# A change to a kernel

A Trainium2 kernel in raw Bass. Each change is traced through the code before it is run; then its result is given, and at the end why.

## The inputs

From the reference program:

~~~python
kernel_name = 'mk_adj_resnorm_d2_adj_64_ac3c1c'
~~~

The reference program's inputs, by name, type and shape:

~~~text
x: float32 [4096, 64]
adj: float32 [4096, 4096]
L0_gnn_W1: float32 [64, 64]
L0_gnn_wih1: float32 [192, 64]
L0_gnn_whh1: float32 [192, 64]
L0_gnn_bih1: float32 [192]
L0_gnn_bhh1: float32 [192]
L0_gnn_W2: float32 [64, 64]
L0_gnn_wih2: float32 [192, 64]
L0_gnn_whh2: float32 [192, 64]
L0_gnn_bih2: float32 [192]
L0_gnn_bhh2: float32 [192]
L1_gnn_weight: float32 [64, 64]
L1_gnn_bias: float32 [64]
~~~

## The kernel

This version passes the check below. Parts that the changes do not touch are left out, as marked.

~~~python
from contextlib import ExitStack
import concourse.bass as bass
from concourse import mybir
F32 = mybir.dt.float32
BF16 = mybir.dt.bfloat16
F16 = mybir.dt.float16
U8 = mybir.dt.uint8
U16 = mybir.dt.uint16
I32 = mybir.dt.int32
U32 = mybir.dt.uint32
ALU = mybir.AluOpType
ACT = mybir.ActivationFunctionType
AX_X = mybir.AxisListType.X
P = 128
N = 4096
D = 64
CW = 512
NCH = N // CW
KT = CW // P
NT = N // P
NP = NT // 2
PW = 2 * CW
SLOTS = 8
NEIGH = 100
GUARD = NT // 2
EDGE_BIT = 7
CODE_ZERO = (1 << EDGE_BIT) + GUARD
CODE_SHIFT = 27
EXP_ONE = 1 << 23
EPS = 1e-5
SET_POOL = 12
BLK = KT * CW
GATES, SIG, TT, TANH, NEWH, RELU, NODE, TO_MID = 1, 2, 3, 4, 5, 6, 7, 8
SUM_A, SUM_B, SUM_C, FOLD, TO_BF, COUNT, START = 7, 11, 15, 1, 3, 5, 6
SQUARE, NORM, SPLIT, CENTER = 8, 9, 14, 15
BLOCKS = {0: 0, 2: 1, 4: 2, 6: 3, 8: 4, 10: 5, 12: 6, 13: 7}
EXPANDS = {1: 2, 3: 3, 5: 4, 7: 5, 9: 6, 11: 7}
CHAIN = {2: 3, 6: 2, 10: 1, 12: 0}
CHAIN_FIRST = {7: (0, 3), 8: (0, 2), 9: (0, 1), 10: (0, 0), 11: (1, 3), 12: (1, 2), 13: (1, 1),
               14: (1, 0)}
LAST_ACT = [(7, 0), (7, 1), (7, 2), (7, 3), (7, 4), (7, 6)]
LAST_DVE = [(6, 7), (6, 0), (6, 1), (6, 2), (6, 3), (6, 5), (6, 4), (6, 6), (7, 5), (7, 7)]
LAST_ACT_STEPS, LAST_DVE_STEPS = [13, 15], [1, 2, 4, 6, 8, 10, 12, 13]
AT_RZ, AT_N, AT_W2, AT_WT = 0, 2 * P, 4 * P, 4 * P + D
AT_BI, AT_BH, AT_BN = AT_WT + D, AT_WT + D + 2, AT_WT + D + 4
CONSTS = AT_BN + 2
BY_ACT = 4
def chain_step(j, k):
    return 4 * j + (3 - k) + 1 + (j > 3)
def build(nc, adj_t, x_t, x_pairs, w1, consts, bias, out, h_dram):
    with ExitStack() as ctx:
        def sb(name, shape, dt):
            return ctx.enter_context(nc.sbuf_tensor(name, shape, dt))
        def sem(name):
            return ctx.enter_context(nc.semaphore(name))
# ... lines 56 to 61 left out
        s_mid = sb("s_mid", [P, NT * D], F32)
# ... lines 63 to 65 left out
        run = [sb(f"run{i}", [P, N], U8) for i in range(2)]
        s_bf = sb("s_bf", [P, CW], BF16)
        mx = sb("mx", [P, CW], F32)
        m_high_t = sb("m_high_t", [P, CW], F32)
        m_high = m_high_t[0:D, :]
        t_n = m_high_t[D:P, :]
        rz = sb("rz", [P, CW], F32)
        n_g = sb("n_t", [P, CW], F32)[D:P, :]
        h_c = sb("h_c", [P, CW], F32)
        sq = sb("sq", [P, KT, D], F32)
        x1s = sb("x1s", [P, KT, 2, D], F32)
        x1, sup_f = x1s[:, :, 0, :], x1s[:, :, 1, :]
# ... lines 78 to 83 left out
        const = sb("const", [P, CONSTS], F32)
        w_rz = [const[:, AT_RZ + i * P:AT_RZ + (i + 1) * P] for i in range(2)]
        w_n = [const[:, AT_N + i * P:AT_N + (i + 1) * P] for i in range(2)]
        w_2 = const[:, AT_W2:AT_W2 + D]
        w_t = const[:, AT_WT:AT_WT + D]
        b_i, b_h, b_n = [const[:, at:at + 2] for at in (AT_BI, AT_BH, AT_BN)]
        w_1 = sb("w_1", [P, P], F32)
        b_rz = sb("b_rz", [P, 2], F32)
        ones_f = sb("ones_f", [D, P], F32)
        w_max = sb("w_max", [P, 4], F32)
        unscale = sb("unscale", [P, 1], F32)
        centre_s = sb("centre_s", [P, D], F32)
        w_s = sb("w_s", [D, D], F32)
        bias_b = sb("bias_b", [P, KT, D], F32)
        ident2 = sb("ident2", [P, D], F32)
        to_x1s = sb("to_x1s", [P, 2 * D], F32)
        centre, to_sup = to_x1s[:, 0:D], to_x1s[:, D:2 * D]
        tri = sb("tri", [P, P], BF16)
        code_bias = sb("code_bias", [P, 1], F32)
        m_acc = [ctx.enter_context(nc.psum_tensor(f"m_acc{i}", [P, CW], F32)) for i in range(2)]
        rz_ps, n_ps = [ctx.enter_context(nc.psum_tensor(name, [P, CW], F32))
                       for name in ("rz_ps", "n_ps")]
        node_ps = rz_ps
        out_ps = [ctx.enter_context(nc.psum_tensor(f"out{i}", [P, CW], F32)) for i in range(4)]
        count_ps, spare_ps = out_ps[0:2], out_ps[3]
        end_ps = out_ps + [m_acc[0], m_acc[1], n_ps, rz_ps]
        def block(j, i):
            at = ((NCH - 1 - j) * NCH + NCH - 1 - i) * BLK
            return codes[:, at:at + BLK]
        def edges(c, b, first, n):
            at = (c * NCH + b) * BLK + first * CW
            return codes[:, at:at + n * CW]
        def quads(b, first, n):
            return codes[:, :].bitcast(U16).rearrange(
                "p (c b e) -> p c b e", c=NCH, b=NCH)[:, first:first + n, b, :]
        def tile_edges(c, k, dt):
            at = c * NCH * BLK
            return codes[:, at:at + NCH * BLK].bitcast(dt).rearrange(
                "p (b k i) -> p b k i", b=NCH, k=KT)[:, :, k, :]
        def running(n, dt):
            return run[n % 2][:, :].bitcast(dt).rearrange("p (b i) -> p b i", b=NCH)
        def acc(i):
            return block(0, i).bitcast(F32)
        def acc_part(i, part):
            return acc(i).rearrange("p (t h d) -> p t h d", h=2, d=D)[:, :, part, :]
# ... lines 129 to 132 left out
        def halves(ps):
            return ps[:, :].rearrange("p (k h d) -> p k h d", h=2, d=D)
# ... lines 135 to 138 left out
        s_bf_made, count_done, start_made = sem("s_bf_made"), sem("count_done"), sem("start_made")
        run_made, codes_made = sem("run_made"), sem("codes_made")
        xw_done, xw_copied = sem("xw_done"), sem("xw_copied")
        high_copied, m_ready = sem("high_copied"), sem("m_ready")
        state_in, rz_done, gates_done = sem("state_in"), sem("rz_done"), sem("gates_done")
        rz_made = sem("rz_made")
        t_made, n_made, d_made, h_made = sem("t_made"), sem("n_made"), sem("d_made"), sem("h_made")
        h_stored, node_done, s_mid_made = sem("h_stored"), sem("node_done"), sem("s_mid_made")
        x_c_in, sq_made, sums_of_sq = sem("x_c_in"), sem("sq_made"), sem("sums_of_sq")
# ... lines 148 to 157 left out
        set_pool, set_dve, scale_made = sem("set_pool"), sem("set_dve"), sem("scale_made")
        w_max_made, bound_done = sem("w_max_made"), sem("bound_done")
        w_s_done, w_s_made, to_sup_done = sem("w_s_done"), sem("w_s_made"), sem("to_sup_done")
        to_sup_made = sem("to_sup_made")
        blk = ctx.enter_context(nc.Block())
        @blk.sync
        def _(sp):
            def load_x(c):
                at = slice(c * 2 * P, (c + 1) * 2 * P)
                sp.dma_start(x_sb[:, at], x_pairs[:, at]).then_inc(x_in[c], 16)
            def state(g, src):
                if g > 0:
                    sp.wait_ge(d_made, 3 * (g - 1) + 1)
                sp.dma_start(mx[D:P, :], src).then_inc(state_in, 16)
            def chunk(g):
                s = g - NCH
                ch = g if s < 0 else NCH - 1 - s
                for q in range(NP):
                    n = g * NP + q
                    if n >= SLOTS:
                        sp.wait_ge(pair_used, n - SLOTS + 1)
                        if n - SLOTS < NCH * NP:
                            sp.wait_ge(mask_made, n - SLOTS + 1)
                    if q == NP - 1:
                        if s < 0:
                            state(g, x_t[:, bass.ts(ch, CW)])
                        else:
                            sp.wait_ge(h_stored, 16 * NCH)
                            state(g, h_dram[:, bass.ts(ch, CW)])
                            if s > 0:
                                sp.wait_ge(node_done, g)
                            sp.dma_start(h_c[0:D, :], x_t[:, bass.ts(ch, CW)]).then_inc(x_c_in, 16)
                    sp.dma_start(stream[:, n % SLOTS, :], adj_t[ch, q])\
                        .then_inc(adj_in[n % SLOTS], 16)
                    if g == 0 and q % 2 == 0 and q < NP - 2:
                        load_x(q // 2 + 1)
                    if g == 0 and q == 4:
                        sp.dma_start(const[:, :], consts).then_inc(consts_loaded, 16)
                        sp.dma_start(bias_b[:, :, :], bias).then_inc(consts_loaded, 16)
            sp.dma_start(w_1[:, :], w1).then_inc(w1_in, 16)
            load_x(0)
            for g in range(2 * NCH):
# ... lines 200 to 209 left out
        def _(pe):
# ... lines 211 to 231 left out
            def count(b):
# ... lines 233 to 235 left out
                nc.tensor.matmul(count_ps[b % 2][:, :], tri[:, :], s_bf[:, :],
                                 start=True, stop=True).then_inc(count_done, 1)
            def gates(g):
                layer = g // NCH
                pe.wait_ge(m_ready, g + 1)
                pe.wait_ge(state_in, 16 * (g + 1))
                if g > 0:
                    pe.wait_ge(h_made, g)
                    if layer == 0 or g == NCH:
                        pe.wait_ge(s_mid_made, g)
                    else:
                        pe.wait_ge(x1_made, g - NCH)
                nc.tensor.matmul(rz_ps[:, :], w_rz[layer], mx[:, :], start=True, stop=True)\
                    .then_inc(rz_done, 1)
                nc.tensor.matmul(n_ps[:, :], w_n[layer], mx[:, :], start=True, stop=True)\
                    .then_inc(gates_done, 1)
            def node(g):
                layer = g // NCH
                pe.wait_ge(h_made, g + 1)
                if layer:
                    pe.wait_ge(x_c_in, 16 * (g - NCH + 1))
                    pe.wait_ge(to_sup_made, 1)
                lo, rhs = (0, to_x1s) if layer else (D, w_2)
                n = 2 * D if layer else D
                for k in range(KT):
                    last = nc.tensor.matmul(node_ps[:, k * n:(k + 1) * n],
                                            h_c[lo:P, k * P:(k + 1) * P], rhs[lo:P, :],
                                            start=True, stop=True)
                last.then_inc(node_done, 1)
            def share(to, w, start, stop):
                for t in range(KT):
                    for k in range(KT):
                        last = nc.tensor.matmul(to[:, t * P:(t + 1) * P],
                                                w[:, k * CW + t * P:k * CW + (t + 1) * P],
                                                sup[:, k, :, :], start=start and t + k == 0,
                                                stop=stop and t + k == 2 * KT - 2)
                return last
# ... lines 273 to 322 left out
            def pass2(s):
                g = NCH + s
                for q in range(NP):
                    if s >= 2 and q in BLOCKS:
                        product_block(s - 2, BLOCKS[q])
                    if q == 0:
                        pe.wait_ge(m_ready, g - 1)
                        if s == 0:
                            pe.wait_ge(s_mid_made, NCH - 1)
                    if s == 0 and q == NP - KT // 2:
                        pe.wait_ge(s_mid_made, NCH)
                    product(g, q, s_mid)
                    if q == GATES:
                        gates(g - 1)
                    if s == 0 and q == COUNT:
                        count(NCH - 1)
                    if q == NODE:
                        node(g - 1)
# ... lines 341 to 356 left out
            pe.wait_ge(sums_of_sq, NCH)
            last_block(j, 6, end_ps[6], True, False).then_inc(held_done, 1)
            pe.wait_ge(sup_made, NCH)
            for i in range(NCH):
                last_block(NCH - 1, i, end_ps[i], i == NCH - 1, True).then_inc(block_done, 1)
        @blk.scalar
        def _(act):
            def high(g):
                act.wait_ge(pair_used, (g + 1) * NP)
                if g > 0:
                    act.wait_ge(m_ready, g)
                nc.scalar.activation(m_high, m_acc[g % 2][D:P, :], ACT.Copy)\
                    .then_inc(high_copied, 1)
            def to_bf(b):
                act.wait_ge(sum_made, 6 * (b + 1))
                if b > 0:
                    act.wait_ge(count_done, b)
                nc.scalar.activation(s_bf[:, :], sums[:, 0:CW // 2].bitcast(U8), ACT.Copy)\
                    .then_inc(s_bf_made, 1)
            def sigmoids(g):
                layer = g // NCH
                act.wait_ge(rz_done, g + 1)
                if g > 0:
                    act.wait_ge(d_made, 3 * g)
                nc.scalar.activation(rz[:, :], rz_ps[:, :], ACT.Sigmoid,
                                     bias=b_rz[:, layer:layer + 1]).then_inc(rz_made, 1)
            def tanh(g):
                layer = g // NCH
                act.wait_ge(t_made, 2 * (g + 1))
                nc.scalar.activation(n_g, t_n, ACT.Tanh,
                                     bias=b_n[D:P, layer:layer + 1]).then_inc(n_made, 1)
            def relu(g):
                act.wait_ge(d_made, 3 * (g + 1))
                if g > 0:
                    act.wait_ge(node_done, g)
                    act.wait_ge(h_stored, 16 * min(g, NCH))
                nc.scalar.activation(h_c[D:P, :], t_n, ACT.Relu).then_inc(h_made, 1)
                if g < NCH:
                    act.wait_ge(h_made, g + 1)
                    act.dma_start(h_dram[:, bass.ts(g, CW)], h_c[D:P, :]).then_inc(h_stored, 16)
            def square(s):
                act.wait_ge(node_done, NCH + s + 1)
                if s > 0:
                    act.wait_ge(sums_of_sq, s)
                nc.scalar.activation(sq[:, :, :], halves(node_ps)[:, :, 0, :], ACT.Square)\
                    .then_inc(sq_made, 1)
            def split_high(s):
                act.wait_ge(x1_made, s + 1)
                if s == NCH - 1:
                    act.wait_ge(held_done, 1)
                elif s > 0:
                    act.wait_ge(block_done, s * NCH)
                nc.scalar.activation(sup[:, :, 0, :], sup_f, ACT.Copy).then_inc(sup_high, 1)
# ... lines 410 to 416 left out
            def expand_last(n):
                j, i = LAST_ACT[n]
                act.wait_ge(codes_made, 4 * (j + 1))
                nc.scalar.activation(last_w(j, i).bitcast(U16), block(j, i), ACT.Relu,
                                     bias=code_bias[:, :], scale=float(P)).then_inc(last_by_act, 1)
# ... lines 422 to 432 left out
                        tanh(b - 1)
                    if q == RELU:
                        relu(b - 1)
            def pass2(s):
                g = NCH + s - 1
                for q in range(NP):
                    if q == 0:
                        high(g)
                    if q == SIG:
                        sigmoids(g)
                    if s == 0 and q == TO_BF:
                        to_bf(NCH - 1)
                    if q == TANH:
                        tanh(g)
                    if q == RELU:
                        relu(g)
                    if s >= 1:
                        if q == SQUARE:
                            square(s - 1)
                        if q == SPLIT:
                            split_high(s - 1)
                    if s >= 2 and q in EXPANDS:
                        expand(s - 2, EXPANDS[q])
                    if 1 <= s < NCH - 1 and q == NP - 1:
                        expand(s - 1, 0)
                        expand(s - 1, 1)
                    if s == NCH - 1 and q in LAST_ACT_STEPS:
                        expand_last(LAST_ACT_STEPS.index(q))
# ... lines 461 to 465 left out
            expand_last(2)
            tanh(g)
            expand_last(3)
            relu(g)
            square(NCH - 1)
            expand_last(4)
            split_high(NCH - 1)
            expand_last(5)
            for i in range(NCH):
                act.wait_ge(y_made, i + 1)
                nc.scalar.activation(ysq[:, i], y[:, i], ACT.Square).then_inc(sq_made, 1)
                b = i - 3
                if 0 <= b < BY_ACT:
                    act.wait_ge(rstd_made, NCH + b + 1)
                    for k in range(KT):
                        last = nc.scalar.activation(o_n[:, b, k, :], y[:, b, k, :],
                                                    ACT.Copy, scale=rstd[:, b, k:k + 1])
                    last.then_inc(o_by_act, 1)
        @blk.gpsimd
        def _(pool):
            nc.gpsimd.memset(ident2[:, :], 0.0).then_inc(set_pool, 1)
            nc.gpsimd.memset(tri[:, :], -1.0).then_inc(set_pool, 1)
            nc.gpsimd.memset(code_bias[:, :], -float(P * CODE_ZERO)).then_inc(set_pool, 1)
            nc.gpsimd.memset(mhalf[:, :], -0.5).then_inc(set_pool, 1)
            nc.gpsimd.memset(centre, -1.0 / D).then_inc(set_pool, 1)
            nc.gpsimd.memset(stat[:, :, :], 0.0).then_inc(set_pool, 1)
            nc.gpsimd.memset(ones_f[:, :], 1.0).then_inc(set_pool, 1)
            pool.wait_ge(set_pool, 7)
            nc.gpsimd.affine_select(out=ident2[:, :], in_=ident2[:, :], compare_op=ALU.not_equal,
                                    fill=1.0, base=0, pattern=[[-1, D]],
                                    channel_multiplier=1).then_inc(set_pool, 2)
            nc.gpsimd.affine_select(out=tri[:, :], in_=tri[:, :], compare_op=ALU.is_gt, fill=0.0,
                                    base=0, pattern=[[-1, P]], channel_multiplier=1)\
                .then_inc(set_pool, 1)
            pool.wait_ge(set_pool, 10)
            nc.gpsimd.affine_select(out=ident2[:, :], in_=ident2[:, :], compare_op=ALU.not_equal,
                                    fill=1.0, base=-D, pattern=[[-1, D]],
                                    channel_multiplier=1).then_inc(set_pool, 2)
            def to_rstd(c, r):
                pool.wait_ge(var_made, c + 1)
                nc.gpsimd.tensor_tensor(rstd[:, r, :], var[:, r, :], mhalf[:, :], ALU.pow)\
                    .then_inc(rstd_made, 1)
            def add_bias(c):
                pool.wait_ge(x1_made, c + 1)
                if c > 0:
                    pool.wait_ge(x1b_made, c)
                nc.gpsimd.tensor_tensor(xb[:, :, :], x1, bias_b[:, :, :], ALU.add)\
                    .then_inc(xb_made, 1)
# ... lines 514 to 525 left out
        def _(dve):
            def xw_copy(c):
                dve.wait_ge(xw_done, c + 1)
                at = s_in[:, c * KT * D:(c + 1) * KT * D]
                nc.vector.tensor_copy(
                    at.rearrange("p (h k d) -> p k h d", h=2, k=2),
                    (rz_ps, n_ps)[c % 2][:, 0:KT * D].rearrange("p (k h d) -> p k h d", h=2, k=2))\
                    .then_inc(xw_copied, 1)
# ... lines 534 to 537 left out
            def constants():
                dve.wait_ge(bound_done, 1)
                nc.vector.tensor_scalar(w_max[:, 1:2], spare_ps[:, 0:1], 2.0 ** -100, None,
                                        ALU.max).then_inc(set_dve, 1)
                dve.wait_ge(set_dve, 1)
                nc.vector.tensor_scalar(w_max[:, 2:3].bitcast(I32), w_max[:, 1:2].bitcast(I32),
                                        0x7F800000, None, ALU.bitwise_and).then_inc(set_dve, 1)
                nc.vector.tensor_tensor(b_rz[:, :], b_i, b_h, ALU.add)\
                    .then_inc(set_dve, 1)
                dve.wait_ge(set_dve, 2)
                nc.vector.tensor_scalar(w_max[:, 3:4].bitcast(I32), w_max[:, 2:3].bitcast(I32),
                                        -1.0, 254.0 * EXP_ONE, ALU.mult, ALU.add)\
                    .then_inc(set_dve, 1)
                dve.wait_ge(set_pool, SET_POOL)
                nc.vector.tensor_tensor(centre, centre, ident2[:, :], ALU.add)\
                    .then_inc(set_dve, 1)
                dve.wait_ge(set_dve, 5)
                nc.vector.tensor_scalar(centre_s[:, :], centre, w_max[:, 3:4], 2.0 ** 7,
                                        ALU.mult, ALU.mult).then_inc(scale_made, 1)
                nc.vector.tensor_scalar(unscale[:, :], w_max[:, 2:3], 2.0 ** (CODE_SHIFT - 7),
                                        None, ALU.mult).then_inc(set_dve, 1)
            def mask(b, q):
                n = b * NP + q
                dve.wait_ge(adj_in[n % SLOTS], 16 * (n // SLOTS + 1))
                nc.vector.tensor_scalar(edges(q // 2, b, 2 * (q % 2), 2), stream[:, n % SLOTS, :],
                                        0.0, None, ALU.not_equal).then_inc(mask_made, 1)
            def sum_quads(b, part):
                to = sums.rearrange("p (c e) -> p c e", c=2)
                dve.wait_ge(mask_made, b * NP + 8 + 4 * part)
                if part == 0:
                    dve.wait_ge(xw_done, 4)
# ... lines 569 to 571 left out
                else:
                    dve.wait_ge(sum_made, 6 * b + part)
                    left, right = to, quads(b, 2 + 2 * part, 2)
                nc.vector.tensor_tensor(to, left, right, ALU.add).then_inc(sum_made, 1)
            def fold_sums(b):
                for step, n in enumerate((2 * CW, CW, CW // 2)):
                    dve.wait_ge(sum_made, 6 * b + 3 + step)
                    nc.vector.tensor_tensor(sums[:, 0:n], sums[:, 0:n], sums[:, n:2 * n], ALU.add)\
                        .then_inc(sum_made, 1)
            def start_run(b):
                dve.wait_ge(count_done, b + 1)
                nc.vector.tensor_scalar(run[0][:, bass.ts(b, CW)], count_ps[b % 2][:, :],
                                        -float(NEIGH), float(NEIGH + GUARD), ALU.max, ALU.add)\
                    .then_inc(start_made, 1)
            def chain(j, k):
                c, n = NCH - 1 - j, chain_step(j, k) - 1
                if n == 0:
                    dve.wait_ge(start_made, NCH)
                else:
                    dve.wait_ge(run_made, n)
                    dve.wait_ge(codes_made, 4 * j + 3 - k)
                if (j, k) != (NCH - 1, 0):
                    nc.vector.tensor_tensor(running(n + 1, U16), running(n, U16),
                                            tile_edges(c, k, U16), ALU.subtract)\
                        .then_inc(run_made, 1)
                    dve.wait_ge(run_made, n + 1)
                at = tile_edges(c, k, U32)
                nc.vector.scalar_tensor_tensor(at, at, EDGE_BIT, running(n, U32),
                                               ALU.logical_shift_left, ALU.bitwise_or)\
                    .then_inc(codes_made, 1)
                if (j, k) == (3, 0):
                    dve.wait_ge(codes_made, 16)
                    nc.vector.tensor_scalar(run[(n + 2) % 2][:, :], run[(n + 1) % 2][:, :],
                                            float(GUARD), None, ALU.max).then_inc(run_made, 1)
            def combine(g):
                dve.wait_ge(pair_used, (g + 1) * NP)
                dve.wait_ge(high_copied, g + 1)
                if g > 0:
                    dve.wait_ge(gates_done, g)
                nc.vector.tensor_tensor(mx[0:D, :], m_acc[g % 2][0:D, :], m_high, ALU.add)\
                    .then_inc(m_ready, 1)
            def n_input(g):
                layer = g // NCH
                dve.wait_ge(rz_made, g + 1)
                dve.wait_ge(gates_done, g + 1)
                if g > 0:
                    dve.wait_ge(h_made, g)
                nc.vector.scalar_tensor_tensor(t_n, n_ps[0:D, :], b_n[0:D, layer:layer + 1],
                                               rz[0:D, :], ALU.add, ALU.mult).then_inc(t_made, 1)
                dve.wait_ge(t_made, 2 * g + 1)
                nc.vector.tensor_tensor(t_n, t_n, n_ps[D:P, :], ALU.add).then_inc(t_made, 1)
            def new_h(g):
                dve.wait_ge(n_made, g + 1)
                nc.vector.tensor_tensor(t_n, mx[D:P, :], n_g, ALU.subtract).then_inc(d_made, 1)
                dve.wait_ge(d_made, 3 * g + 1)
                nc.vector.tensor_tensor(t_n, t_n, rz[D:P, :], ALU.mult).then_inc(d_made, 1)
                dve.wait_ge(d_made, 3 * g + 2)
                nc.vector.tensor_tensor(t_n, t_n, n_g, ALU.add).then_inc(d_made, 1)
            def to_s_mid(c):
                dve.wait_ge(node_done, c + 1)
                nc.vector.tensor_copy(s_mid[:, bass.ts(c, KT * D)], node_ps[:, 0:KT * D])\
                    .then_inc(s_mid_made, 1)
            xw_copy(0)
            for b in range(NCH):
                for q in range(NP):
# ... lines 637 to 647 left out
                    if b > 0:
# ... lines 649 to 651 left out
                            n_input(b - 1)
                        if q == NEWH:
                            new_h(b - 1)
                        if q == START:
                            start_run(b - 1)
                        if q == TO_MID:
                            to_s_mid(b - 1)
                    if b == 1 and q == 9:
                        dve.wait_ge(w_s_done, 1)
                        nc.vector.tensor_copy(w_s[:, :], spare_ps[0:D, 0:D]).then_inc(w_s_made, 1)
                    if b == 1 and q == 13:
                        dve.wait_ge(to_sup_done, 1)
                        nc.vector.tensor_copy(to_sup, spare_ps[:, D:2 * D])\
                            .then_inc(to_sup_made, 1)
            def sum_squares(n, r, src):
                dve.wait_ge(sq_made, n + 1)
                nc.vector.tensor_reduce(stat[:, r, :], src, AX_X, ALU.add).then_inc(sums_of_sq, 1)
            def add_eps(n, r):
                dve.wait_ge(sums_of_sq, n + 1)
                nc.vector.tensor_scalar(var[:, r, :], stat[:, r, :], 1.0 / D, EPS,
                                        ALU.mult, ALU.add).then_inc(var_made, 1)
            def make_x1s():
                nc.vector.tensor_tensor(x1s[:, :, :, :].rearrange("p k h d -> p k (h d)"),
# ... lines 675 to 677 left out
            def variance(s):
                sum_squares(s, 0, sq[:, :, :])
                add_eps(s, 0)
# ... lines 681 to 702 left out
            def expand_last(n):
                j, i = LAST_DVE[n]
                if n == 0:
                    dve.wait_ge(wexp_made, 5 * NCH)
                dve.wait_ge(codes_made, 4 * (j + 1))
                nc.vector.tensor_scalar(last_w(j, i).bitcast(U16), block(j, i), float(P),
                                        -float(P * CODE_ZERO), ALU.mult, ALU.add)\
                    .then_inc(last_by_dve, 1)
# ... lines 711 to 719 left out
            def pass2(s):
                g = NCH + s - 1
                for q in range(NP):
                    if q == 0:
                        combine(g)
                    if s == 0 and q == FOLD:
                        fold_sums(NCH - 1)
                    if q == TT:
                        n_input(g)
                    if q == NEWH:
                        new_h(g)
                    if s == 0 and q == START:
                        start_run(NCH - 1)
                    if s == 0 and q == TO_MID:
                        to_s_mid(NCH - 1)
                    if s >= 1:
                        if q == NORM:
                            variance(s - 1)
                        if q == NORM + 1:
                            norm(s - 1)
                        if q == SPLIT:
                            split_low(s - 1)
                        if q == CENTER:
                            centre_x1b(s - 1)
                    if s == 0 and q in CHAIN_FIRST:
                        chain(*CHAIN_FIRST[q])
                    if 0 < s < NCH - 1 and q in CHAIN:
                        chain(s + 1, CHAIN[q])
                    if s >= 2 and q in BLOCKS:
                        accumulate(s - 2, BLOCKS[q])
                    if s == NCH - 1 and q in LAST_DVE_STEPS:
                        expand_last(LAST_DVE_STEPS.index(q))
            for s in range(NCH):
                pass2(s)
            def x1b_nodes(i):
                return x1b[:, i * KT * D:(i + 1) * KT * D].rearrange("p (k d) -> p k d", d=D)
            def base(i):
                dve.wait_ge(parts_summed, i + 1)
                dve.wait_ge(x1b_made, i + 1)
                nc.vector.scalar_tensor_tensor(x1b_nodes(i), acc_part(i, 0), unscale[:, 0:1],
                                               x1b_nodes(i), ALU.mult, ALU.add)\
                    .then_inc(base_made, 1)
# ... lines 762 to 767 left out
            n_input(g)
            expand_last(8)
            new_h(g)
            expand_last(9)
            base(1)
            base(2)
            base(3)
# ... lines 775 to 780 left out
            centre_x1b(NCH - 1)
            def end_part(i, part):
                return halves(end_ps[i])[:, :, part, :]
            def scale_out(i):
# ... lines 785 to 810 left out
def kernel(x, adj, L0_gnn_W1, L0_gnn_wih1, L0_gnn_whh1, L0_gnn_bih1, L0_gnn_bhh1, L0_gnn_W2,
# ... lines 812 to 819 left out
    consts = np.zeros((P, CONSTS), np.float32)
    for i, (wih, whh, bi, bh) in enumerate((
# ... lines 822 to 825 left out
        consts[D:P, AT_RZ + i * P:AT_RZ + (i + 1) * P] = whh_t[:, 0:P]
        consts[0:D, AT_N + i * P + D:AT_N + (i + 1) * P] = wih_t[:, P:3 * D]
        consts[D:P, AT_N + i * P:AT_N + i * P + D] = whh_t[:, P:3 * D]
        consts[:, AT_BI + i], consts[:, AT_BH + i] = bi[0:P], bh[0:P]
        consts[0:D, AT_BN + i], consts[D:P, AT_BN + i] = bh[P:3 * D], bi[P:3 * D]
    consts[D:P, AT_W2:AT_W2 + D] = L0_gnn_W2
    consts[0:D, AT_WT:AT_WT + D] = np.asarray(L1_gnn_weight).T
    w1 = np.zeros((P, P), np.float32)
    w1[0:D, 0:D] = w1[D:P, D:P] = L0_gnn_W1
# ... lines 835 to 844 left out
    aps = {name: nc.dram_tensor(f"in_{name}", a.shape, mybir.dt.from_np(a.dtype),
                                kind="ExternalInput").ap() for name, a in arrays.items()}
    out = nc.dram_tensor("out_nodes", (N, D), F32, kind="ExternalOutput").ap()
    h_dram = nc.dram_tensor("h_dram", (D, N), F32, kind="Internal").ap()
    aps["bias"] = aps["bias"].unsqueeze(1).to_broadcast([P, KT, D])
    build(nc, out=out.rearrange("(p c k) d -> c p k d", k=KT, p=P), h_dram=h_dram, **aps)
    r = run_bass_kernel_spmd(nc, [{f"in_{name}": a for name, a in arrays.items()}], core_ids=[0])
    return r.results[0]["out_nodes"]
~~~

## The check

Each version is built for the chip and then run in the instruction-level simulator with its race detector on. The run must end, and the outputs must be finite and agree with the reference within bounds. A version can fail by a data race, a semaphore race, a deadlock, NaN or inf, wrong values, a read of memory that it has not written, or a refusal by the build. The simulator fills memory that was never written with NaN and refuses most reads of bytes that still belong to an earlier tile. The race detector takes semaphore waits and drains, with what follows from them, as order. Queue order serves between TensorE's matmuls and transposes, except in the row-tile case below; on another engine it does not order a compute instruction's write after an earlier compute instruction's read, whatever the distance. It also counts as data races, when nothing orders them, two engines on one PSUM bank and 32-partition quadrant, reads included; two matmuls from different row tiles of one tiling mode into one bank and quadrant; and two Pool instructions in which different Q7 cores both read or both write the same 16 partitions, the cores being counted from each operand's start partition. A wait on an engine's compute instruction covers its earlier compute instructions. Most reads of SBUF or PSUM bytes last written under another tensor's name are refused, padding included.

## Change 1, to the kernel above

~~~diff
--- before.py
+++ after.py
@@ -28,7 +28,8 @@
 CODE_SHIFT = 27
 EXP_ONE = 1 << 23
 EPS = 1e-5
-SET_POOL = 12
+SET_POOL = 14
+HW = CW // 2
 BLK = KT * CW
 GATES, SIG, TT, TANH, NEWH, RELU, NODE, TO_MID = 1, 2, 3, 4, 5, 6, 7, 8
 SUM_A, SUM_B, SUM_C, FOLD, TO_BF, COUNT, START = 7, 11, 15, 1, 3, 5, 6
@@ -41,9 +42,9 @@
 LAST_ACT = [(7, 0), (7, 1), (7, 2), (7, 3), (7, 4), (7, 6)]
 LAST_DVE = [(6, 7), (6, 0), (6, 1), (6, 2), (6, 3), (6, 5), (6, 4), (6, 6), (7, 5), (7, 7)]
 LAST_ACT_STEPS, LAST_DVE_STEPS = [13, 15], [1, 2, 4, 6, 8, 10, 12, 13]
-AT_RZ, AT_N, AT_W2, AT_WT = 0, 2 * P, 4 * P, 4 * P + D
-AT_BI, AT_BH, AT_BN = AT_WT + D, AT_WT + D + 2, AT_WT + D + 4
-CONSTS = AT_BN + 2
+AT_RZ, AT_N, AT_W2, AT_WT = 0, 2 * P, 4 * P, 5 * P
+AT_BI, AT_BH, AT_BNI, AT_BNH = AT_WT + D, AT_WT + D + 4, AT_WT + D + 8, AT_WT + D + 10
+CONSTS = AT_BNH + 2
 BY_ACT = 4
 def chain_step(j, k):
     return 4 * j + (3 - k) + 1 + (j > 3)
@@ -66,12 +67,14 @@
         run = [sb(f"run{i}", [P, N], U8) for i in range(2)]
         s_bf = sb("s_bf", [P, CW], BF16)
         mx = sb("mx", [P, CW], F32)
-        m_high_t = sb("m_high_t", [P, CW], F32)
-        m_high = m_high_t[0:D, :]
-        t_n = m_high_t[D:P, :]
+        m_high = sb("m_high", [D, CW], F32)
+        t_n = sb("t_n", [P, HW], F32)
         rz = sb("rz", [P, CW], F32)
-        n_g = sb("n_t", [P, CW], F32)[D:P, :]
-        h_c = sb("h_c", [P, CW], F32)
+        r_g, z_g = rz[:, 0:HW], rz[:, HW:CW]
+        n_g = sb("n_g", [P, HW], F32)
+        xh = sb("xh", [P, HW], F32)
+        x_res = sb("x_res", [P, HW], F32)
+        h_c = sb("h_c", [P, HW], F32)
         sq = sb("sq", [P, KT, D], F32)
         x1s = sb("x1s", [P, KT, 2, D], F32)
         x1, sup_f = x1s[:, :, 0, :], x1s[:, :, 1, :]
@@ -84,11 +87,12 @@
         const = sb("const", [P, CONSTS], F32)
         w_rz = [const[:, AT_RZ + i * P:AT_RZ + (i + 1) * P] for i in range(2)]
         w_n = [const[:, AT_N + i * P:AT_N + (i + 1) * P] for i in range(2)]
-        w_2 = const[:, AT_W2:AT_W2 + D]
+        w_2 = const[:, AT_W2:AT_W2 + P]
         w_t = const[:, AT_WT:AT_WT + D]
-        b_i, b_h, b_n = [const[:, at:at + 2] for at in (AT_BI, AT_BH, AT_BN)]
+        b_i, b_h = const[:, AT_BI:AT_BI + 4], const[:, AT_BH:AT_BH + 4]
+        b_ni, b_nh = const[:, AT_BNI:AT_BNI + 2], const[:, AT_BNH:AT_BNH + 2]
         w_1 = sb("w_1", [P, P], F32)
-        b_rz = sb("b_rz", [P, 2], F32)
+        b_rz = sb("b_rz", [P, 4], F32)
         ones_f = sb("ones_f", [D, P], F32)
         w_max = sb("w_max", [P, 4], F32)
         unscale = sb("unscale", [P, 1], F32)
@@ -96,10 +100,11 @@
         w_s = sb("w_s", [D, D], F32)
         bias_b = sb("bias_b", [P, KT, D], F32)
         ident2 = sb("ident2", [P, D], F32)
-        to_x1s = sb("to_x1s", [P, 2 * D], F32)
-        centre, to_sup = to_x1s[:, 0:D], to_x1s[:, D:2 * D]
+        to_x1s = sb("to_x1s", [P, 2 * P], F32)
+        centre = sb("centre", [P, D], F32)
         tri = sb("tri", [P, P], BF16)
         code_bias = sb("code_bias", [P, 1], F32)
+        start_bias = sb("start_bias", [P, 1], F32)
         m_acc = [ctx.enter_context(nc.psum_tensor(f"m_acc{i}", [P, CW], F32)) for i in range(2)]
         rz_ps, n_ps = [ctx.enter_context(nc.psum_tensor(name, [P, CW], F32))
                        for name in ("rz_ps", "n_ps")]
@@ -141,6 +146,7 @@
         xw_done, xw_copied = sem("xw_done"), sem("xw_copied")
         high_copied, m_ready = sem("high_copied"), sem("m_ready")
         state_in, rz_done, gates_done = sem("state_in"), sem("rz_done"), sem("gates_done")
+        xh_in, guarded = sem("xh_in"), sem("guarded")
         rz_made = sem("rz_made")
         t_made, n_made, d_made, h_made = sem("t_made"), sem("n_made"), sem("d_made"), sem("h_made")
         h_stored, node_done, s_mid_made = sem("h_stored"), sem("node_done"), sem("s_mid_made")
@@ -165,10 +171,11 @@
             def load_x(c):
                 at = slice(c * 2 * P, (c + 1) * 2 * P)
                 sp.dma_start(x_sb[:, at], x_pairs[:, at]).then_inc(x_in[c], 16)
-            def state(g, src):
+            def state(g, src, src_h):
                 if g > 0:
                     sp.wait_ge(d_made, 3 * (g - 1) + 1)
                 sp.dma_start(mx[D:P, :], src).then_inc(state_in, 16)
+                sp.dma_start(xh[:, :], src_h).then_inc(xh_in, 16)
             def chunk(g):
                 s = g - NCH
                 ch = g if s < 0 else NCH - 1 - s
@@ -180,13 +187,14 @@
                             sp.wait_ge(mask_made, n - SLOTS + 1)
                     if q == NP - 1:
                         if s < 0:
-                            state(g, x_t[:, bass.ts(ch, CW)])
+                            state(g, x_t[:, bass.ts(ch, CW)], x_pairs[:, bass.ts(ch, HW)])
                         else:
                             sp.wait_ge(h_stored, 16 * NCH)
-                            state(g, h_dram[:, bass.ts(ch, CW)])
+                            state(g, h_dram[ch].rearrange("(e d) w -> d e w", e=2), h_dram[ch])
                             if s > 0:
-                                sp.wait_ge(node_done, g)
-                            sp.dma_start(h_c[0:D, :], x_t[:, bass.ts(ch, CW)]).then_inc(x_c_in, 16)
+                                sp.wait_ge(h_made, g)
+                            sp.dma_start(x_res[:, :], x_pairs[:, bass.ts(ch, HW)])\
+                                .then_inc(x_c_in, 16)
                     sp.dma_start(stream[:, n % SLOTS, :], adj_t[ch, q])\
                         .then_inc(adj_in[n % SLOTS], 16)
                     if g == 0 and q % 2 == 0 and q < NP - 2:
@@ -245,21 +253,24 @@
                         pe.wait_ge(s_mid_made, g)
                     else:
                         pe.wait_ge(x1_made, g - NCH)
-                nc.tensor.matmul(rz_ps[:, :], w_rz[layer], mx[:, :], start=True, stop=True)\
-                    .then_inc(rz_done, 1)
-                nc.tensor.matmul(n_ps[:, :], w_n[layer], mx[:, :], start=True, stop=True)\
-                    .then_inc(gates_done, 1)
+                for to, w, done in ((rz_ps, w_rz[layer], rz_done), (n_ps, w_n[layer], gates_done)):
+                    for part in range(2):
+                        for e in range(2):
+                            last = nc.tensor.matmul(to[e * D:(e + 1) * D, bass.ts(part, HW)],
+                                                    w[:, part * D:(part + 1) * D],
+                                                    mx[:, e * HW:(e + 1) * HW],
+                                                    start=True, stop=True)
+                        if part or done is rz_done:
+                            last.then_inc(done, 1)
             def node(g):
                 layer = g // NCH
                 pe.wait_ge(h_made, g + 1)
                 if layer:
-                    pe.wait_ge(x_c_in, 16 * (g - NCH + 1))
-                    pe.wait_ge(to_sup_made, 1)
-                lo, rhs = (0, to_x1s) if layer else (D, w_2)
-                n = 2 * D if layer else D
-                for k in range(KT):
-                    last = nc.tensor.matmul(node_ps[:, k * n:(k + 1) * n],
-                                            h_c[lo:P, k * P:(k + 1) * P], rhs[lo:P, :],
+                    pe.wait_ge(to_sup_made, 4)
+                rhs, n = (to_x1s, 2 * D) if layer else (w_2, D)
+                to = node_ps[:, 0:KT * n].rearrange("p (e k n) -> p k e n", e=2, n=n)
+                for k in range(2):
+                    last = nc.tensor.matmul(to[:, k], h_c[:, k * P:(k + 1) * P], rhs[:, :],
                                             start=True, stop=True)
                 last.then_inc(node_done, 1)
             def share(to, w, start, stop):
@@ -365,7 +376,7 @@
                 act.wait_ge(pair_used, (g + 1) * NP)
                 if g > 0:
                     act.wait_ge(m_ready, g)
-                nc.scalar.activation(m_high, m_acc[g % 2][D:P, :], ACT.Copy)\
+                nc.scalar.activation(m_high[:, :], m_acc[g % 2][D:P, :], ACT.Copy)\
                     .then_inc(high_copied, 1)
             def to_bf(b):
                 act.wait_ge(sum_made, 6 * (b + 1))
@@ -375,25 +386,35 @@
                     .then_inc(s_bf_made, 1)
             def sigmoids(g):
                 layer = g // NCH
-                act.wait_ge(rz_done, g + 1)
-                if g > 0:
-                    act.wait_ge(d_made, 3 * g)
-                nc.scalar.activation(rz[:, :], rz_ps[:, :], ACT.Sigmoid,
-                                     bias=b_rz[:, layer:layer + 1]).then_inc(rz_made, 1)
+                for part in range(2):
+                    act.wait_ge(rz_done, 2 * g + part + 1)
+                    if g > 0:
+                        act.wait_ge(t_made, 2 * g - 1) if part == 0 else act.wait_ge(d_made, 3 * g)
+                    nc.scalar.activation(rz[:, bass.ts(part, HW)], rz_ps[:, bass.ts(part, HW)],
+                                         ACT.Sigmoid,
+                                         bias=b_rz[:, 2 * layer + part:2 * layer + part + 1])\
+                        .then_inc(rz_made, 1)
             def tanh(g):
                 layer = g // NCH
                 act.wait_ge(t_made, 2 * (g + 1))
-                nc.scalar.activation(n_g, t_n, ACT.Tanh,
-                                     bias=b_n[D:P, layer:layer + 1]).then_inc(n_made, 1)
+                nc.scalar.activation(n_g[:, :], t_n[:, :], ACT.Tanh,
+                                     bias=b_ni[:, layer:layer + 1]).then_inc(n_made, 1)
             def relu(g):
                 act.wait_ge(d_made, 3 * (g + 1))
                 if g > 0:
                     act.wait_ge(node_done, g)
-                    act.wait_ge(h_stored, 16 * min(g, NCH))
-                nc.scalar.activation(h_c[D:P, :], t_n, ACT.Relu).then_inc(h_made, 1)
-                if g < NCH:
-                    act.wait_ge(h_made, g + 1)
-                    act.dma_start(h_dram[:, bass.ts(g, CW)], h_c[D:P, :]).then_inc(h_stored, 16)
+                    act.wait_ge(h_stored, 16 * g)
+                nc.scalar.activation(h_c[:, :], t_n[:, :], ACT.Relu).then_inc(h_made, 1)
+                act.wait_ge(h_made, g + 1)
+                act.dma_start(h_dram[g], h_c[:, :]).then_inc(h_stored, 16)
+            def to_s_mid(c):
+                act.wait_ge(node_done, c + 1)
+                nc.scalar.activation(s_mid[:, bass.ts(c, KT * D)], node_ps[:, 0:KT * D], ACT.Copy)\
+                    .then_inc(s_mid_made, 1)
+            def start_run(b):
+                act.wait_ge(count_done, b + 1)
+                nc.scalar.activation(run[0][:, bass.ts(b, CW)], count_ps[b % 2][:, :], ACT.Relu,
+                                     bias=start_bias[:, :]).then_inc(start_made, 1)
             def square(s):
                 act.wait_ge(node_done, NCH + s + 1)
                 if s > 0:
@@ -433,6 +454,10 @@
                         tanh(b - 1)
                     if q == RELU:
                         relu(b - 1)
+                    if q == START:
+                        start_run(b - 1)
+                    if q == TO_MID:
+                        to_s_mid(b - 1)
             def pass2(s):
                 g = NCH + s - 1
                 for q in range(NP):
@@ -444,8 +469,13 @@
                         to_bf(NCH - 1)
                     if q == TANH:
                         tanh(g)
-                    if q == RELU:
-                        relu(g)
+                    if s == 0:
+                        if q == RELU:
+                            relu(g)
+                        if q == START:
+                            start_run(NCH - 1)
+                        if q == TO_MID:
+                            to_s_mid(NCH - 1)
                     if s >= 1:
                         if q == SQUARE:
                             square(s - 1)
@@ -466,7 +496,6 @@
             expand_last(2)
             tanh(g)
             expand_last(3)
-            relu(g)
             square(NCH - 1)
             expand_last(4)
             split_high(NCH - 1)
@@ -487,17 +516,19 @@
             nc.gpsimd.memset(tri[:, :], -1.0).then_inc(set_pool, 1)
             nc.gpsimd.memset(code_bias[:, :], -float(P * CODE_ZERO)).then_inc(set_pool, 1)
             nc.gpsimd.memset(mhalf[:, :], -0.5).then_inc(set_pool, 1)
-            nc.gpsimd.memset(centre, -1.0 / D).then_inc(set_pool, 1)
+            nc.gpsimd.memset(centre[:, :], -1.0 / D).then_inc(set_pool, 1)
             nc.gpsimd.memset(stat[:, :, :], 0.0).then_inc(set_pool, 1)
             nc.gpsimd.memset(ones_f[:, :], 1.0).then_inc(set_pool, 1)
-            pool.wait_ge(set_pool, 7)
+            nc.gpsimd.memset(start_bias[:, :], float(NEIGH)).then_inc(set_pool, 1)
+            nc.gpsimd.memset(to_x1s[:, :], 0.0).then_inc(set_pool, 1)
+            pool.wait_ge(set_pool, 9)
             nc.gpsimd.affine_select(out=ident2[:, :], in_=ident2[:, :], compare_op=ALU.not_equal,
                                     fill=1.0, base=0, pattern=[[-1, D]],
                                     channel_multiplier=1).then_inc(set_pool, 2)
             nc.gpsimd.affine_select(out=tri[:, :], in_=tri[:, :], compare_op=ALU.is_gt, fill=0.0,
                                     base=0, pattern=[[-1, P]], channel_multiplier=1)\
                 .then_inc(set_pool, 1)
-            pool.wait_ge(set_pool, 10)
+            pool.wait_ge(set_pool, 12)
             nc.gpsimd.affine_select(out=ident2[:, :], in_=ident2[:, :], compare_op=ALU.not_equal,
                                     fill=1.0, base=-D, pattern=[[-1, D]],
                                     channel_multiplier=1).then_inc(set_pool, 2)
@@ -549,10 +580,10 @@
                                         -1.0, 254.0 * EXP_ONE, ALU.mult, ALU.add)\
                     .then_inc(set_dve, 1)
                 dve.wait_ge(set_pool, SET_POOL)
-                nc.vector.tensor_tensor(centre, centre, ident2[:, :], ALU.add)\
+                nc.vector.tensor_tensor(centre[:, :], centre[:, :], ident2[:, :], ALU.add)\
                     .then_inc(set_dve, 1)
                 dve.wait_ge(set_dve, 5)
-                nc.vector.tensor_scalar(centre_s[:, :], centre, w_max[:, 3:4], 2.0 ** 7,
+                nc.vector.tensor_scalar(centre_s[:, :], centre[:, :], w_max[:, 3:4], 2.0 ** 7,
                                         ALU.mult, ALU.mult).then_inc(scale_made, 1)
                 nc.vector.tensor_scalar(unscale[:, :], w_max[:, 2:3], 2.0 ** (CODE_SHIFT - 7),
                                         None, ALU.mult).then_inc(set_dve, 1)
@@ -578,15 +609,14 @@
                     dve.wait_ge(sum_made, 6 * b + 3 + step)
                     nc.vector.tensor_tensor(sums[:, 0:n], sums[:, 0:n], sums[:, n:2 * n], ALU.add)\
                         .then_inc(sum_made, 1)
-            def start_run(b):
-                dve.wait_ge(count_done, b + 1)
-                nc.vector.tensor_scalar(run[0][:, bass.ts(b, CW)], count_ps[b % 2][:, :],
-                                        -float(NEIGH), float(NEIGH + GUARD), ALU.max, ALU.add)\
-                    .then_inc(start_made, 1)
+            def guard():
+                dve.wait_ge(start_made, NCH)
+                nc.vector.tensor_scalar(run[0][:, :].bitcast(U16), run[0][:, :].bitcast(U16),
+                                        float(GUARD * 257), None, ALU.add).then_inc(guarded, 1)
             def chain(j, k):
                 c, n = NCH - 1 - j, chain_step(j, k) - 1
                 if n == 0:
-                    dve.wait_ge(start_made, NCH)
+                    dve.wait_ge(guarded, 1)
                 else:
                     dve.wait_ge(run_made, n)
                     dve.wait_ge(codes_made, 4 * j + 3 - k)
@@ -608,29 +638,37 @@
                 dve.wait_ge(high_copied, g + 1)
                 if g > 0:
                     dve.wait_ge(gates_done, g)
-                nc.vector.tensor_tensor(mx[0:D, :], m_acc[g % 2][0:D, :], m_high, ALU.add)\
+                nc.vector.tensor_tensor(mx[0:D, :], m_acc[g % 2][0:D, :], m_high[:, :], ALU.add)\
                     .then_inc(m_ready, 1)
             def n_input(g):
                 layer = g // NCH
-                dve.wait_ge(rz_made, g + 1)
+                dve.wait_ge(rz_made, 2 * g + 1)
                 dve.wait_ge(gates_done, g + 1)
                 if g > 0:
                     dve.wait_ge(h_made, g)
-                nc.vector.scalar_tensor_tensor(t_n, n_ps[0:D, :], b_n[0:D, layer:layer + 1],
-                                               rz[0:D, :], ALU.add, ALU.mult).then_inc(t_made, 1)
+                nc.vector.scalar_tensor_tensor(t_n[:, :], n_ps[:, 0:HW], b_nh[:, layer:layer + 1],
+                                               r_g, ALU.add, ALU.mult).then_inc(t_made, 1)
                 dve.wait_ge(t_made, 2 * g + 1)
-                nc.vector.tensor_tensor(t_n, t_n, n_ps[D:P, :], ALU.add).then_inc(t_made, 1)
+                nc.vector.tensor_tensor(t_n[:, :], t_n[:, :], n_ps[:, HW:CW], ALU.add)\
+                    .then_inc(t_made, 1)
             def new_h(g):
                 dve.wait_ge(n_made, g + 1)
-                nc.vector.tensor_tensor(t_n, mx[D:P, :], n_g, ALU.subtract).then_inc(d_made, 1)
+                dve.wait_ge(xh_in, 16 * (g + 1))
+                nc.vector.tensor_tensor(t_n[:, :], xh[:, :], n_g[:, :], ALU.subtract)\
+                    .then_inc(d_made, 1)
                 dve.wait_ge(d_made, 3 * g + 1)
-                nc.vector.tensor_tensor(t_n, t_n, rz[D:P, :], ALU.mult).then_inc(d_made, 1)
+                dve.wait_ge(rz_made, 2 * g + 2)
+                nc.vector.tensor_tensor(t_n[:, :], t_n[:, :], z_g, ALU.mult).then_inc(d_made, 1)
                 dve.wait_ge(d_made, 3 * g + 2)
-                nc.vector.tensor_tensor(t_n, t_n, n_g, ALU.add).then_inc(d_made, 1)
-            def to_s_mid(c):
-                dve.wait_ge(node_done, c + 1)
-                nc.vector.tensor_copy(s_mid[:, bass.ts(c, KT * D)], node_ps[:, 0:KT * D])\
-                    .then_inc(s_mid_made, 1)
+                nc.vector.tensor_tensor(t_n[:, :], t_n[:, :], n_g[:, :], ALU.add)\
+                    .then_inc(d_made, 1)
+            def residual(g):
+                dve.wait_ge(d_made, 3 * (g + 1))
+                dve.wait_ge(x_c_in, 16 * (g - NCH + 1))
+                dve.wait_ge(node_done, g)
+                dve.wait_ge(h_stored, 16 * NCH)
+                nc.vector.scalar_tensor_tensor(h_c[:, :], t_n[:, :], 0.0, x_res[:, :],
+                                               ALU.max, ALU.add).then_inc(h_made, 1)
             xw_copy(0)
             for b in range(NCH):
                 for q in range(NP):
@@ -652,17 +690,17 @@
                             n_input(b - 1)
                         if q == NEWH:
                             new_h(b - 1)
-                        if q == START:
-                            start_run(b - 1)
-                        if q == TO_MID:
-                            to_s_mid(b - 1)
                     if b == 1 and q == 9:
                         dve.wait_ge(w_s_done, 1)
                         nc.vector.tensor_copy(w_s[:, :], spare_ps[0:D, 0:D]).then_inc(w_s_made, 1)
                     if b == 1 and q == 13:
                         dve.wait_ge(to_sup_done, 1)
-                        nc.vector.tensor_copy(to_sup, spare_ps[:, D:2 * D])\
-                            .then_inc(to_sup_made, 1)
+                        for e in range(2):
+                            rows = slice(e * D, (e + 1) * D)
+                            nc.vector.tensor_copy(to_x1s[rows, e * P:e * P + D], centre[rows, :])\
+                                .then_inc(to_sup_made, 1)
+                            nc.vector.tensor_copy(to_x1s[rows, e * P + D:(e + 1) * P],
+                                                  spare_ps[rows, D:2 * D]).then_inc(to_sup_made, 1)
             def sum_squares(n, r, src):
                 dve.wait_ge(sq_made, n + 1)
                 nc.vector.tensor_reduce(stat[:, r, :], src, AX_X, ALU.add).then_inc(sums_of_sq, 1)
@@ -728,10 +766,10 @@
                         n_input(g)
                     if q == NEWH:
                         new_h(g)
+                        if s >= 1:
+                            residual(g)
                     if s == 0 and q == START:
-                        start_run(NCH - 1)
-                    if s == 0 and q == TO_MID:
-                        to_s_mid(NCH - 1)
+                        guard()
                     if s >= 1:
                         if q == NORM:
                             variance(s - 1)
@@ -768,6 +806,7 @@
             n_input(g)
             expand_last(8)
             new_h(g)
+            residual(g)
             expand_last(9)
             base(1)
             base(2)
@@ -826,9 +865,14 @@
         consts[D:P, AT_RZ + i * P:AT_RZ + (i + 1) * P] = whh_t[:, 0:P]
         consts[0:D, AT_N + i * P + D:AT_N + (i + 1) * P] = wih_t[:, P:3 * D]
         consts[D:P, AT_N + i * P:AT_N + i * P + D] = whh_t[:, P:3 * D]
-        consts[:, AT_BI + i], consts[:, AT_BH + i] = bi[0:P], bh[0:P]
-        consts[0:D, AT_BN + i], consts[D:P, AT_BN + i] = bh[P:3 * D], bi[P:3 * D]
-    consts[D:P, AT_W2:AT_W2 + D] = L0_gnn_W2
+        for e in range(2):
+            rows = slice(e * D, (e + 1) * D)
+            for part in range(2):
+                consts[rows, AT_BI + 2 * i + part] = bi[part * D:(part + 1) * D]
+                consts[rows, AT_BH + 2 * i + part] = bh[part * D:(part + 1) * D]
+            consts[rows, AT_BNI + i], consts[rows, AT_BNH + i] = bi[P:3 * D], bh[P:3 * D]
+    for e in range(2):
+        consts[e * D:(e + 1) * D, AT_W2 + e * D:AT_W2 + (e + 1) * D] = L0_gnn_W2
     consts[0:D, AT_WT:AT_WT + D] = np.asarray(L1_gnn_weight).T
     w1 = np.zeros((P, P), np.float32)
     w1[0:D, 0:D] = w1[D:P, D:P] = L0_gnn_W1
@@ -845,7 +889,7 @@
     aps = {name: nc.dram_tensor(f"in_{name}", a.shape, mybir.dt.from_np(a.dtype),
                                 kind="ExternalInput").ap() for name, a in arrays.items()}
     out = nc.dram_tensor("out_nodes", (N, D), F32, kind="ExternalOutput").ap()
-    h_dram = nc.dram_tensor("h_dram", (D, N), F32, kind="Internal").ap()
+    h_dram = nc.dram_tensor("h_dram", (NCH, P, HW), F32, kind="Internal").ap()
     aps["bias"] = aps["bias"].unsqueeze(1).to_broadcast([P, KT, D])
     build(nc, out=out.rearrange("(p c k) d -> c p k d", k=KT, p=P), h_dram=h_dram, **aps)
     r = run_bass_kernel_spmd(nc, [{f"in_{name}": a for name, a in arrays.items()}], core_ids=[0])
~~~

### Trace

1. The diff, in order.
- Constants: `SET_POOL = 14`, `HW = 256`; `w_2` widens to P columns; biases become `b_i`/`b_h` (4 columns) and `b_ni`/`b_nh` (2).
- SBUF: `m_high`, `t_n`, `n_g`, `xh`, `x_res`, `h_c` become separate tensors; `rz` splits into `r_g`, `z_g`; `to_x1s` is [128, 256]; `centre` and `start_bias` stand alone.
- Semaphores: `xh_in` and `guarded` are new.
- SP: `state` loads `mx[D:P]` and `xh`; `x_res` replaces `h_c[0:D]`.
- PE: `gates` becomes eight matmuls into `rz_ps` and `n_ps`; `node` becomes two matmuls.
- ACT: `sigmoids` runs in two parts; `tanh` and `relu` are packed; `to_s_mid` and `start_run` arrive; `relu` leaves pass 2.
- Pool: two memsets are added.
- DVE: `guard` and `residual` arrive; `n_input`, `new_h` and the `to_x1s` copies change.
- Host: constants are repacked; `h_dram` becomes (8, 128, 256).

2. Pool counts. Nine memsets give 9. The two selects add 2 and 1, giving 12, and the last adds 2, giving 14. The waits at 9, 12 and `SET_POOL` agree. `centre` is memset before the first wait. DVE adds `ident2` to it after `set_pool` reaches 14. `set_dve` then counts max 1, and 2, `b_rz` 3, subtract 4, `centre` 5, so the wait at 5 covers it.

3. `to_x1s`. Pool zeroes all of it, and DVE writes four 64-by-64 pieces, each with one `to_sup_made` increment. The value 4 is what `node` waits for. The block for e=0 is rows 0:64, columns 0:128; for e=1 it is rows 64:128, columns 128:256. This is block diagonal as intended. The PSUM operand `spare_ps[rows, D:2 * D]` is legal for VectorE.

4. `node` shapes. Layer 0: n=64, `node_ps[:, 0:256]` is viewed as p k e n, and `to[:, k]` is [128, 2, 64] against rhs [128, 128]. Layer 1: n=128, the view spans 512 columns, and each output holds 256 elements. One bank is 512 fp32, so both fit. Tile t = 2e+k receives half e, columns k*128, which is node order within the chunk. All contract over 128 rows, so there is one row tile.

5. State buffers. For g>0 SP waits `d_made >= 3(g-1)+1`. At g=1 that is 1, reached by the subtract that read `xh`. That subtract follows `n_input(0)`, which waited for `gates_done >= 1`, so `mx` is free too. `x_res` is reloaded after `h_made >= g`. For g=9 this is the increment of `residual(8)`, its reader. The DMA source `h_dram[ch]` rearranged to [64, 2, 256] meets destination [64, 512]: both hold 32768 elements. Whether the builder takes unequal dimension lists is not printed; nothing shown refuses it.

6. `h_c` and `h_made`. `relu(g)` for g=0..7 gives 1..8, and `residual(g)` for g=8..15 gives 9..16. `residual(8)` waits for `node_done >= 8`, and node 7 waited for `h_made >= 8`, so the increments of two engines are ordered. It also waits for `h_stored >= 128`, so the last store has read `h_c`. `relu(3)` waits for `h_stored >= 48`, which are the three earlier stores, each issued after the previous was complete. That closes the overwrite.

7. Start of the run. Old: max(count, -100) + 116. New: Relu(count + 100), then a U16 add of 16*257 = 4112, which is 16 in each byte. Each byte is at most 100 before the add, so no carry arises, and 65535 is below 2^24, so fp32 is exact. `guard` waits for `start_made >= 8`, and the first `chain` waits for `guarded`. Values and order hold.

8. `gates`, by hand for g=0. The issue order on PE is:
- `rz_ps[0:64, 0:256]`, then `rz_ps[64:128, 0:256]` with `rz_done` to 1;
- `rz_ps[0:64, 256:512]`, then `rz_ps[64:128, 256:512]` with `rz_done` to 2;
- four into `n_ps`, the last raising `gates_done` to 1, since `if part or done is rz_done` skips part 0 there.

For g=7 the counts are 15, 16 and 8; for g=15 they are 31, 32 and 16. `sigmoids` waits for 2g+1 and 2g+2, so the counts match. Every matmul is a closed group, so clearing the written bits by `start=True` loses no sum: data stays.

9. Does anything keep ACT off the bank while PE fills the second half? `rz_ps` is [128, 512] F32, 2 KiB per partition, exactly one bank. In `sigmoids(0)`, part 0 has `act.wait_ge(rz_done, 1)` and then reads `rz_ps[:, bass.ts(0, HW)]` over all four quadrants. After raising `rz_done` to 1, PE has no wait before its third and fourth matmuls, which write columns 256:512 of the same bank in quadrants 0-1 and 2-3. For g=0 ACT has no further wait. For g=7 it adds `t_made >= 13`, from `n_input(6)`, and for g=15 `t_made >= 29`, from `n_input(14)`. Both concern earlier trips and say nothing of the part 1 matmuls of this trip.

10. The columns are disjoint, yet the Trainium skill's PSUM page says that two engines on one bank and 32-partition quadrant collide whatever the address, and that the guard must be by bank and quadrant. ScalarE reading against TensorE writing is among the measured cases. The check counts it as a data race. The old single matmul left PE nothing further to write in `rz_ps` before `sigmoids` had read it.

11. The other direction: next writes into `rz_ps` come from `node(g)` after `h_made >= g+1`, which needs `d_made`, whose second step waited for `rz_made >= 2g+2`. That is ordered. `n_input` reads `n_ps` only after `gates_done`, when all four matmuls are done, so that bank is clean.

12. Remaining `rz` hazards. Part 0 overwrites `r_g` after `t_made >= 2g-1`, its reader in `n_input(g-1)`. Part 1 overwrites `z_g` after `d_made >= 3g`. Both are ordered.

13. Weighing. The one fault found is the pair in step 9: the part 0 Sigmoid read and the part 1 matmul writes on the bank of `rz_ps`, unordered in every trip from g=0. It does not depend on a left-out line. The DMA shape in step 5 is a lesser doubt that would appear at build. The forecast is a data race, reported as a PSUM bank conflict.

Verdict before the run: it fails with a data race (chance of passing: 4 in 100).

### Result

The version failed with a data race.

~~~text
PsumBankConflict: PSUM bank conflict (core 0): Activation READ(rz_ps) and the earlier PE WRITE(rz_ps) both use PSUM bank 2, partitions 0-31, and nothing orders them: the earlier instruction is PE instruction #56 and engine Activation is only synchronized with PE instructions through #55.
Prior Instruction I-885 :  PE Matmult out=[dt.float32@rz_ps_set+256:[[512, 64], [1, 256]]] in=[dt.float32@mx_set:[[512, 128], [1, 256]], dt.float32@const_set+64:[[716, 128], [1, 64]]] start_tensor_calc=True stop_tensor_calc=True tile_size=(128, 64) tile_position=(0, 0) 
Current Instruction I-3040 : ACT Activation wait:S[rz_done]>=1 out=[dt.float32@rz_set:[[512, 128], [1, 256]]] in=[dt.float32@rz_ps_set:[[512, 128], [1, 256]], dt.float32@b_rz_set:[[4, 128], [1, 1]], 1, 0] func=ActivationFunctionType.Sigmoid  update:S[rz_made]++1
~~~

## Trying a fix

Step 9 found this fault. I-885, PE instruction #56, is the third gate matmul (`rz_ps+256`, weights at `const_set+64`); I-3040 is the part 0 Sigmoid, released by `rz_done>=1`, synchronized through #55. Both use bank 2, partitions 0-31. Part 0 needs the full pair of increments.

~~~diff
--- before.py
+++ after.py
@@ -388,5 +388,5 @@
                 layer = g // NCH
                 for part in range(2):
-                    act.wait_ge(rz_done, 2 * g + part + 1)
+                    act.wait_ge(rz_done, 2 * g + 2)
                     if g > 0:
                         act.wait_ge(t_made, 2 * g - 1) if part == 0 else act.wait_ge(d_made, 3 * g)
~~~

Each trip raises `rz_done` twice, the second time on the fourth and last matmul into `rz_ps`. Both Sigmoids now follow it, while `node(g)` still reaches the bank only after both reads. PE waits for nothing between those matmuls, so no deadlock arises. `n_ps` is already guarded by `gates_done`. The remaining risk is a later fault hidden by this early stop, likely around a left-out wait on `set_pool` or the moved `start_run`. Chance of passing: 85 in 100.

The patched version passed the check.

The run confirms the repair under this check and shows no second fault; the later fault that the forecast feared did not appear. The patched version was not run on a chip. The changed wait cures the fault. It gives up the overlap of the part 0 Sigmoid with the part 1 matmuls, which one shared bank does not allow. The first `rz_done` increment of each trip stays, though no printed wait needs it alone.

## Why change 1 failed

The deciding rule is in the check and the Trainium skill's PSUM page: two engines must be kept apart by bank and 32-partition quadrant, not by address. Before the change, one matmul wrote all of `rz_ps` and raised `rz_done` once, so the Sigmoid started after every gate write of its trip into `rz_ps`.

A chip would be exposed too: the page measured a TensorE write against a ScalarE read, disjoint columns included, as error 1004 with mostly wrong read data. This kernel on a chip is not run.

The trace in hindsight. Steps 9 and 10 decided it, and both hold. One item of step 1 is too broad: `relu` does not leave pass 2 altogether, since `if s == 0:` keeps `relu(g)` there for g=7, as step 6 counts it. Step 5 left open whether the builder takes the [64, 2, 256] source for the [64, 512] destination. The build accepted it, and the patched version keeps it. The fault rested on no left-out line.

To carry over. When one semaphore increment per matmul group is split so that a reader on another engine can start early, check whether the later matmuls still write the same PSUM bank and 32-partition quadrants; disjoint columns do not separate them.
